# A change to a kernel

A Trainium2 kernel in Tile for eight cores. Each change is traced through the code before it is run; then its result is given, and at the end why.

## The kernel

This version passes the check below. Parts that the changes do not touch are left out, as marked.

~~~python
import ml_dtypes
import numpy as np
import concourse.bass as bass
from concourse import mybir
from concourse.libnrt import PhysicalAddress, get_dma_mask_from_physical, logical_to_physical_core_id
BF = mybir.dt.bfloat16
F32 = mybir.dt.float32
U32 = mybir.dt.uint32
U16 = mybir.dt.uint16
I32 = mybir.dt.int32
AF = mybir.ActivationFunctionType
OP = mybir.AluOpType
AX = mybir.AxisListType
POOL = mybir.EngineType.Pool
def input_shard_spec():
    ab = ("core_a", "core_b")
    return {"x": (ab, "hbm", None), "ctx_1024": (ab, None, None), "condB_tau": (ab,), "fside_BxS2_0": (ab, None)}
def make_consts():
# ... lines 19 to 23 left out
    parts["i15"] = np.tile(np.arange(16)[None, :], (128, 1))
# ... lines 25 to 29 left out
    parts["i128"] = np.tile(p[None, :], (128, 1))
# ... lines 31 to 34 left out
    return np.concatenate(list(parts.values()), axis=1).astype(ml_dtypes.bfloat16), cols
def kernel(tc, ins, outs):
    nc = tc.nc
    out = outs[0][:, :, :].flatten_outer_dims()
    X = lambda n: ins["L0_xcond_" + n]
# ... lines 40 to 43 left out
    NB = 15
    with tc.sbuf_pool(name="w", bufs=1) as W, tc.sbuf_pool(name="t", bufs=2) as T, tc.psum_pool(name="ps", bufs=8) as PS:
        def psa():
            return PS.tile([128, 512], F32, name="pa")
        def psat():
            return PS.tile([128, 1024], BF, name="pa")
        def ps2(n):
            return psa()[:].rearrange("p (a b) -> p a b", a=n)
        v, sc, po, te = nc.vector, nc.scalar, nc.gpsimd, nc.tensor
# ... lines 53 to 59 left out
        xin = W.tile([128, 4, 512], BF, name="xin")
        xd = ins["x"][:, :, :].flatten_outer_dims().rearrange("(c p) d -> p c d", p=128)
        ctxn = W.tile([64, 512], BF, name="ctxn")
        wn = {n: W.tile([128, 4, 512], BF, name="n" + n) for n in ("Wk", "Wq", "Wv", "Wo")}
        wT = {n: W.tile([128, 4, 512], BF, name="t" + n) for n in ("Wk", "Wq", "Wv", "Wo")}
# ... lines 65 to 68 left out
        brow = W.tile([12, 128], BF, name="brow")
        bvr = W.tile([1, 512], BF, name="bvr")
        bor = W.tile([128, 512], BF, name="bor")
        taub = W.tile([128, 1], BF, name="taub")
        dl = W.tile([1, 64], BF, name="dl")
        gaten = W.tile([8, 512], BF, name="gaten")
# ... lines 75 to 77 left out
        shd = W.tile([128, 4, 512], BF, name="shd")
# ... lines 79 to 82 left out
        with nc.allow_non_contiguous_dma(reason="small"):
# ... lines 84 to 86 left out
            nc.scalar.dma_start(out=taub[:], in_=ins["condB_tau"][:].partition_broadcast(128))
            half("Wk", 1)
            nc.scalar.dma_start(out=brow[4:8, :], in_=X("bk")[:].rearrange("(a b) -> a b", b=128))
            nc.scalar.dma_start(out=brow[0:4, :], in_=X("bq")[:].rearrange("(a b) -> a b", b=128))
            nc.sync.dma_start(out=xin[:, 0:2], in_=xd[:, 0:2])
            half("Wq", 0)
            half("Wq", 1)
            nc.sync.dma_start(out=xin[:, 2:4], in_=xd[:, 2:4])
            po.dma_start(out=brow[8:12, :], in_=G("sh_up_b")[:].rearrange("(a b) -> a b", b=128))
            po.dma_start(out=dl[:], in_=ins["fside_BxS2_0"][:, :])
            po.dma_start(out=bvr[:], in_=X("bv")[:].unsqueeze(0))
            ldw(nc.sync, wn["Wv"][:], X("Wv")[:, :])
            ldw(nc.sync, wn["Wo"][:], X("Wo")[:, :])
            po.dma_start(out=bor[:], in_=X("bo")[:].partition_broadcast(128))
            po.dma_start(out=gaten[:], in_=G("gate_w")[:, :])
            ldw(nc.sync, shu[:], G("sh_up_w")[:, :])
            ldw(nc.sync, shd[:], G("sh_down_w")[:, :])
            po.dma_start(out=cs[:, c1:], in_=cst_d[:, c1:])
            po.dma_start(out=db9[0:8, :], in_=G("down_b")[:, :])
            po.dma_start(out=db9[8:9, :], in_=G("sh_down_b")[:].unsqueeze(0))
            po.dma_start(out=upb[:], in_=G("up_b")[:, :])
        for e in range(8):
# ... lines 109 to 114 stand in the diff
        i512 = W.tile([128, 512], U16, name="i512")
        po.iota(i512[:], [[1, 512]], base=0, channel_multiplier=0)
        eps = W.tile([128, 1], F32, name="eps")
        v.memset(eps[:], 1e-5)
        combT = W.tile([9, 512], BF, name="combT")
        v.memset(combT[:], 1.0)
        vbd = W.tile([128, 8, 66], BF, name="vbd")
        v.memset(vbd[:], 0.0)
        for h in range(2):
            v.memset(vbd[64 * h:64 * h + 64, :, 33 * h + 32:33 * h + 33], 1.0)
        s32 = float(1.0 / np.sqrt(np.float32(32.0)))
        st = [dict() for _ in range(4)]
        x2 = W.tile([128, 4, 512], F32, name="x2")
        xb = x2
        xn2T = W.tile([128, 512, 4], BF, name="xn2T")
        xg = W.tile([128, NB * 128, 4], BF, name="xg")
        zi = W.tile([128, 8], U16, name="zi")
        po.memset(zi[:], 0)
        po.memset(xn2T[:, 0:48, :], 0.0)
        po.indirect_copy(xg[:, 0:48], xn2T[:, 0:48], zi[:, 0:3], i_know_this_is_slow=True)
        xf = xg[:].rearrange("p t k -> p (t k)")
        aP = [xf[:, 512 * i:512 * i + 512] for i in range(4)]
# ... lines 137 to 426 stand in the diff
        v.tensor_reduce(den[:], d9[:, :, 0:8], axis=AX.X, op=OP.add)
        v.scalar_tensor_tensor(den[:].unsqueeze(2), den[:].unsqueeze(2), 1e-20, d9[:, :, 8:9], op0=OP.mult, op1=OP.add)
        v.tensor_scalar(den[:], den[:], 1.0, None, op0=OP.add)
        wk = W.tile([128, 2, 4], F32, name="wk")
        v.reciprocal(wk[:, 0], den[:])
        tt(wk[:, 1].unsqueeze(2), wk[:, 0].unsqueeze(2), d9[:, :, 8:9], OP.mult)
# ... lines 433 to 439 stand in the diff
        v.tensor_copy(Lw[:], wp_[:, 0, 0:NB])
        cm = W.tile([128, 2, 4, 8], BF, name="cm")
        tt(cm[:], OH[:], wk[:].unsqueeze(3).broadcast_to([128, 2, 4, 8]), OP.mult)
        cmb = W.tile([128, 4, 8], BF, name="cmb")
        tt(cmb[:], cm[:, 0], cm[:, 1], OP.add)
        ctq = psat()
# ... lines 446 to 453 stand in the diff
        eoi = W.tile([1, 8], I32, name="eoi")
        v.tensor_copy(eoi[:, 0:7], eo[0:1, :])
        pc32 = W.tile([128, 1], F32, name="pc32")
        v.tensor_copy(pc32[:], K["pc"])
        OB = W.tile([8, 16], BF, name="OB")
        v.tensor_copy(OB[:, 0:8], ident[0:8, 0:8])
        v.tensor_scalar(OB[:, 8:15], eo[0:8, :], pc32[0:8, 0:1], None, op0=OP.is_equal)
        ubp = ps2(2)
        for hc in range(4):
            te.matmul(ubp[:, 0, hc * 16:hc * 16 + 15], lhsT=upb[:, hc * 128:(hc + 1) * 128], rhs=OB[:, 0:15], start=True, stop=True)
        ub = W.tile([128, 4, NB], F32, name="ub")
        v.tensor_copy(ub[:], ubp[:, 0, 0:64].rearrange("p (a b) -> p a b", b=16)[:, :, 0:NB])
        ye = [wT[("Wk", "Wq", "Wv", "Wo")[b // 4]][:, b % 4] for b in range(NB)]
        Cb = [wn[("Wk", "Wq", "Wv", "Wo")[b // 4]][:, b % 4] for b in range(NB)]
        regs = {}
        hts = {}
        def e_up(b):
            if b >= 8:
                regs[b] = te.value_load(eoi[0:1, b - 8:b - 7], min_val=0, max_val=7)
            up = psa()
            for hc in range(4):
# ... lines 475 to 483 left out
            sc.activation(hT[:], hb[:], AF.Silu)
            hts[b] = hT
            v.tensor_scalar(Cb[b], i512[:], Lt[:, b:b + 1], Lw[:, b:b + 1], op0=OP.is_equal, op1=OP.mult)
        def e_dn(b):
            dp = psa()
            for k in range(4):
# ... lines 490 to 493 left out
                te.matmul(dp[:], lhsT=hts[b][:, k], rhs=w_, start=k == 0, stop=k == 3)
            sc.copy(ye[b], dp[:])
        for b in range(NB):
# ... lines 497 to 499 left out
        e_dn(NB - 1)
        mine = [shu[:, c] for c in range(4)]
        for c in range(4):
            ac = acc[c]
            te.matmul(ac[:], lhsT=combT[:, c * 128:(c + 1) * 128], rhs=db9[:], start=False, stop=False)
# ... lines 505 to 511 stand in the diff
            for arm in tc.SwitchCoreId([POOL]):
                base = arm.logical - arm.logical % 8
                rank = arm.logical % 8
                dst = PhysicalAddress.from_phys(logical_to_physical_core_id(base, arm.node_id_4), node_id=arm.node_id_4)
                mask = get_dma_mask_from_physical(int(arm) % 128, dst.phys)
                if rank:
                    for c in range(4):
                        cc.remote_dma(every[c][:, rank - 1], mine[c], remote_sem=sems[c], pid=dst.pnc, routing_id=dst.rid, dma_engine_mask=mask)
                else:
                    cc.wait_entry_barrier(synchronizes=[])
                    n = sum(bin(get_dma_mask_from_physical(logical_to_physical_core_id(base + r, arm.node_id_4), dst.phys)).count("1") for r in range(1, 8))
# ... lines 523 to 528 stand in the diff
~~~

## The check

Each version is built for the chip and then run in the instruction-level simulator with its race detector on. The run must end, and the outputs must be finite and agree with the reference within bounds. A version can fail by a data race, a semaphore race, a deadlock, NaN or inf, wrong values, a read of memory that it has not written, or a refusal by the build. The simulator fills memory that was never written with NaN and refuses most reads of bytes that still belong to an earlier tile. Tile gives a tile its slot at its first write; tiles of one tag take their slots in the order in which the code first writes them, while other ready work may be reordered; a deadlock over slots is found when the kernel is built. The race detector takes semaphore waits and drains, with what follows from them, as order. Queue order serves between TensorE's matmuls and transposes, except in the row-tile case below; on another engine it does not order a compute instruction's write after an earlier compute instruction's read, whatever the distance. It also counts as data races, when nothing orders them, two engines on one PSUM bank and 32-partition quadrant, reads included; two matmuls from different row tiles of one tiling mode into one bank and quadrant; and two Pool instructions in which different Q7 cores both read or both write the same 16 partitions, the cores being counted from each operand's start partition. A wait on an engine's compute instruction covers its earlier compute instructions. Most reads of SBUF or PSUM bytes last written under another tensor's name are refused, padding included.

## Change 1, to the kernel above

~~~diff
--- before.py
+++ after.py
@@ -109,6 +109,7 @@
             ldw(nc.sync, upA[:, e], G("up_w")[e])
             ldw(nc.sync, dnA[:, e], G("down_w")[e])
         pid = nc.sync.partition_id()
+        pid_a = nc.scalar.partition_id()
         K = {n: cs[:, a:b] for n, (a, b) in cols.items()}
         ident = K["ident"]
         ones = K["ones"][0:1, :]
@@ -137,290 +138,355 @@
         aPT = [xf[:, 2048 + 512 * i:2560 + 512 * i].rearrange("p (a b) -> p a b", a=4) for i in range(4)]
         aqT = [xf[:, 4096 + 512 * i:4608 + 512 * i].rearrange("p (a b) -> p a b", a=4) for i in range(4)]
         aOT = [xf[:, 6144 + 512 * i:6656 + 512 * i].rearrange("p (a b) -> p a b", a=4) for i in range(2)]
-        def ln_stats(src, tag):
-            s6 = T.tile([128, 6], F32, name="s6" + tag)
-            v.bn_stats(s6[:], src)
-            mv = T.tile([128, 2], F32, name="mv" + tag, bufs=4)
-            v.bn_aggr(mv[:], s6[:])
-            return mv
-        def ln_rs(mv, tag):
-            rs = T.tile([128, 1], F32, name="rs" + tag, bufs=4)
-            sc.activation(rs[:], mv[:, 1:2], AF.Ln, bias=eps[:, 0:1])
-            sc.activation(rs[:], rs[:], AF.Exp, scale=-0.5)
-            return rs
-        def ln_x(src, mv, rs, tag):
-            o = T.tile([128, 512], BF, name="xn" + tag)
-            v.tensor_scalar(o[:], src, mv[:, 0:1], rs[:, 0:1], op0=OP.subtract, op1=OP.mult)
-            return o
-        def s_ln(c):
-            mv = ln_stats(xin[:, c], "a")
-            rs = ln_rs(mv, "a")
-            st[c]["xn"] = ln_x(xin[:, c], mv, rs, "a")
-            if c == 3:
-                v.tensor_copy(x2[:, :, 0:1], rs[:].unsqueeze(1).broadcast_to([128, 4, 1]))
-        def s_tr(c):
-            tp = psat()
-            for k in range(4):
-                te.transpose(tp[:, k * 128:(k + 1) * 128], st[c]["xn"][:, k * 128:(k + 1) * 128], ident)
-            xnT = T.tile([128, 4, 128], BF, name="xnT")
-            sc.copy(xnT[:], tp[:, 0:512].rearrange("p (a b) -> p a b", a=4))
-            st[c]["xnT"] = xnT
-        def s_q(c):
-            qp = psa()
-            for j in range(4):
-                for k in range(4):
-                    te.matmul(qp[:, j * 128:(j + 1) * 128], lhsT=wT["Wq"][:, k, j * 128:(j + 1) * 128], rhs=st[c]["xnT"][:, k], start=k == 0, stop=k == 3)
-            qT = aqT[c]
-            v.tensor_tensor(qT, qp[:].rearrange("p (a b) -> p a b", a=4), bT[:, 0:4].unsqueeze(2).broadcast_to([128, 4, 128]), op=OP.add)
-            st[c]["qT"] = qT
-        def s_sc(c, h):
-            sp = psa()
-            te.matmul(sp[:].rearrange("p (a b) -> p a b", b=64), lhsT=K["ones"], rhs=dls[:].unsqueeze(1).broadcast_to([128, 8, 64]), start=True, stop=False)
-            for jj in range(2):
-                j = 2 * h + jj
-                te.matmul(sp[:, jj * 256:(jj + 1) * 256], lhsT=st[c]["qT"][:, j], rhs=kbd[:, j].rearrange("p a b -> p (a b)"), start=False, stop=jj == 1)
-            mx = T.tile([128, 8], BF, name="mx", bufs=4)
-            v.tensor_reduce(mx[:], sp[:].rearrange("p (h k) -> p h k", k=64), axis=AX.X, op=OP.max)
-            st[c]["s%d" % h] = (sp, mx)
         mTs = [W.tile([128, 128], BF, name=f"mT{i}") for i in range(4)]
         for i in range(4):
             po.memset(mTs[i][:], 0.0)
         dls = W.tile([128, 64], BF, name="dls")
         po.memset(dls[:], 0.0)
-        def s_mx(c, h):
-            sp, mx = st[c]["s%d" % h]
-            tp = psat()
-            te.transpose(tp[0:8, 0:128], mx[:], ident)
-            mT = mTs[(2 * c + h) % 4]
-            v.tensor_copy(mT[0:8, :], tp[0:8, 0:128])
-            st[c]["m%d" % h] = (sp, mT)
-        def s_ex(c, h):
-            sp, mT = st[c]["m%d" % h]
-            te.matmul(sp[:], lhsT=mT[:], rhs=E8[:].rearrange("p a b -> p (a b)"), start=False, stop=True, skip_group_check=True)
-            P = aP[(2 * c + h) % 4]
-            sc.activation(P, sp[:], AF.Exp)
-            st[c]["P%d" % h] = P
-        def s_pt(c, h):
-            tp = psat()
+        every = [W.tile([128, 7, 512], BF, name=f"every{c}") for c in range(4)]
+        ops, order = {}, []
+        def op(name, eng, dur, deps, fn, rel=0.0, ps=(), tail=0.0):
+            ops[name] = dict(n=name, e=eng, d=dur, deps=list(deps), fn=fn, rel=rel, ps=list(ps), tail=tail)
+            order.append(name)
+        D = {}
+        ctxT = W.tile([128, 4, 2, 64], BF, name="ctxT")
+        E8 = W.tile([128, 8, 64], BF, name="E8")
+        taus = W.tile([128, 1], F32, name="taus")
+        bT = W.tile([128, 12], F32, name="bT")
+        bks = W.tile([128, 4], F32, name="bks")
+        kT = W.tile([128, 4, 64], BF, name="kT")
+        kbd = W.tile([128, 4, 4, 64], BF, name="kbd")
+        gateT = W.tile([128, 4, 8], BF, name="gateT")
+        def f_ctx():
+            D["ctp"] = psat()
+            for k in range(4):
+                te.transpose(D["ctp"][:, k * 64:(k + 1) * 64], ctxn[:, k * 128:(k + 1) * 128], ident[0:64, 0:64])
+        op("ctx", "P", .3, [], f_ctx, 11.5, ["ctp"])
+        op("ctxe", "A", .48, ["ctx"], lambda: sc.copy(ctxT[:], D["ctp"][:, 0:256].rearrange("p (k m) -> p k m", k=4).unsqueeze(2).broadcast_to([128, 4, 2, 64])), ps=["ctp"])
+        op("E8", "V", .34, [], lambda: v.tensor_scalar(E8[:], ident[:, 0:8].unsqueeze(2).broadcast_to([128, 8, 64]), -1.0, None, op0=OP.mult), 10.85)
+        op("taus", "V", .07, [], lambda: v.tensor_scalar(taus[:], taub[:], s32, None, op0=OP.mult), 12.4)
+        def f_btp():
+            D["btp"] = psat()
+            te.transpose(D["btp"][:, 0:8], brow[0:8, :], ident[0:8, 0:8])
+        op("btp", "P", .1, [], f_btp, 14.3, ["btp"])
+        op("bT", "V", .1, ["btp"], lambda: v.tensor_copy(bT[:, 0:8], D["btp"][:, 0:8]), ps=["btp"])
+        op("bks", "V", .13, ["bT", "taus"], lambda: v.tensor_scalar(bks[:], bT[:, 4:8], taus[:, 0:1], None, op0=OP.mult))
+        op("dls", "V", .1, [], lambda: v.tensor_scalar(dls[0:1, :], dl[:], s32, None, op0=OP.mult), 14.0)
+        def wtr(n, h, eng, rel):
+            key = n + str(h)
+            def f():
+                D[key] = psat()
+                for k in range(4):
+                    for kk in range(2):
+                        te.transpose(D[key][:, k * 256 + kk * 128: k * 256 + kk * 128 + 128], wn[n][:, 2 * h + kk, k * 128:(k + 1) * 128], ident)
+            def g():
+                o = wT[n][:, :, 256 * h:256 * h + 256]
+                i = D[key][:].rearrange("p (a b) -> p a b", a=4)
+                v.tensor_copy(o, i) if eng == "V" else sc.copy(o, i)
+            op(key, "P", .53, [], f, rel, [key])
+            op(key + "e", eng, .6 if eng == "V" else .9, [key], g, ps=[key])
+        wtr("Wk", 0, "A", 12.3)
+        wtr("Wk", 1, "V", 13.15)
+        wtr("Wq", 0, "A", 14.8)
+        wtr("Wq", 1, "V", 16.0)
+        wtr("Wv", 0, "A", 18.8)
+        wtr("Wv", 1, "V", 18.8)
+        wtr("Wo", 0, "A", 20.4)
+        wtr("Wo", 1, "V", 20.4)
+        def f_kp(jh):
+            if jh == 0:
+                D["kp0"] = psa()
+            else:
+                D["kp1"] = psa()
+            kp = D["kp%d" % jh]
+            for jj in range(2):
+                j = 2 * jh + jj
+                for k in range(4):
+                    te.matmul(kp[:, jj * 64:(jj + 1) * 64], lhsT=wT["Wk"][:, k, j * 128:(j + 1) * 128], rhs=ctxT[:, k, 0, :], start=k == 0, stop=k == 3)
+        def f_kT(jh):
+            js = slice(2 * jh, 2 * jh + 2)
+            v.scalar_tensor_tensor(kT[:, js], D["kp%d" % jh][:, 0:128].rearrange("p (j m) -> p j m", j=2), taus[:, 0:1], bks[:, js].unsqueeze(2).broadcast_to([128, 2, 64]), op0=OP.mult, op1=OP.add)
+        def f_kbd(jh):
+            js = slice(2 * jh, 2 * jh + 2)
+            v.tensor_tensor(kbd[:, js], kT[:, js].unsqueeze(2).broadcast_to([128, 2, 4, 64]), K["hm"].unsqueeze(1).unsqueeze(3).broadcast_to([128, 2, 4, 64]), op=OP.mult)
+        for jh in range(2):
+            op("kp%d" % jh, "P", .3, ["Wk%de" % jh, "ctxe"], lambda jh=jh: f_kp(jh), ps=["kp%d" % jh])
+            op("kT%d" % jh, "V", .26, ["kp%d" % jh, "bks"], lambda jh=jh: f_kT(jh), ps=["kp%d" % jh])
+            op("kbd%d" % jh, "V", .6, ["kT%d" % jh], lambda jh=jh: f_kbd(jh))
+        def f_vp():
+            D["vp"] = psa()
+            te.matmul(D["vp"][:], lhsT=ones, rhs=bvr[:], start=True, stop=False)
+            for k in range(4):
+                te.matmul(D["vp"][:], lhsT=ctxT[:, k].rearrange("p a b -> p (a b)"), rhs=wT["Wv"][:, k], start=False, stop=k == 3)
+        op("vp", "P", 1.45, ["Wv0e", "Wv1e"], f_vp, 14.0, ps=["vp"])
+        def f_vb(h):
+            vv = D["vp"][:].rearrange("p (a h d) -> p a h d", h=2, d=32)
+            v.tensor_copy(vbd[64 * h:64 * h + 64, :, 33 * h:33 * h + 32], vv[64 * h:64 * h + 64, :, h, :])
+        op("vb0", "V", .33, ["vp"], lambda: f_vb(0), ps=["vp"])
+        op("vb1", "V", .33, ["vp"], lambda: f_vb(1), ps=["vp"])
+        def f_gt():
+            D["gtp"] = psat()
+            for k in range(4):
+                te.transpose(D["gtp"][:, k * 8:(k + 1) * 8], gaten[:, k * 128:(k + 1) * 128], ident[0:8, 0:8])
+            te.transpose(D["gtp"][:, 32:44], brow[:], ident[0:12, 0:12])
+        op("gt", "P", .2, [], f_gt, 17.0, ps=["gtp"])
+        def f_gt2():
+            v.tensor_copy(gateT[:], D["gtp"][:, 0:32].rearrange("p (k m) -> p k m", k=4))
+            v.tensor_copy(bT[:, 8:12], D["gtp"][:, 40:44])
+        op("gte", "V", .15, ["gt"], f_gt2, ps=["gtp"])
+        def lnops(c, tag, src, deps, rel):
+            s6 = T.tile([128, 6], F32, name="s6" + tag, bufs=4)
+            mv = T.tile([128, 2], F32, name="mv" + tag, bufs=4)
+            rs = T.tile([128, 1], F32, name="rs" + tag, bufs=4)
+            o = every["ab".index(tag)][:, c]
+            p = f"{tag}{c}"
+            op(p + "bn", "V", .6, deps, lambda: v.bn_stats(s6[:], src), rel)
+            op(p + "ag", "V", .07, [p + "bn"], lambda: v.bn_aggr(mv[:], s6[:]))
+            op(p + "ln", "A", .19, [p + "ag"], lambda: sc.activation(rs[:], mv[:, 1:2], AF.Ln, bias=eps[:, 0:1]))
+            op(p + "rs", "A", .09, [p + "ln"], lambda: sc.activation(rs[:], rs[:], AF.Exp, scale=-0.5))
+            op(p + "xn", "V", .32 if tag == "a" else .46, [p + "rs"], lambda: v.tensor_scalar(o, src, mv[:, 0:1], rs[:, 0:1], op0=OP.subtract, op1=OP.mult))
+            return o, rs
+        def tr4(key, src):
+            D[key] = psat()
+            for k in range(4):
+                te.transpose(D[key][:, k * 128:(k + 1) * 128], src[:, k * 128:(k + 1) * 128], ident)
+        v4 = lambda key: D[key][:, 0:512].rearrange("p (a b) -> p a b", a=4)
+        def f_q(c):
+            D[f"qp{c}"] = psa()
+            for j in range(4):
+                for k in range(4):
+                    te.matmul(D[f"qp{c}"][:, j * 128:(j + 1) * 128], lhsT=wT["Wq"][:, k, j * 128:(j + 1) * 128], rhs=xnT[c][:, k], start=k == 0, stop=k == 3)
+        xnT = [every[2][:, c].rearrange("p (a b) -> p a b", a=4) for c in range(4)]
+        for c in range(4):
+            xn, rs = lnops(c, "a", xin[:, c], [], (13.95, 13.95, 16.8, 16.8)[c])
+            if c == 3:
+                def f_tag(rs=rs):
+                    v.tensor_copy(x2[:, :, 0:1], rs[:].unsqueeze(1).broadcast_to([128, 4, 1]))
+                    for i in range(4):
+                        po.tensor_tensor(xb[:, i], xin[:, i], bor[:], op=OP.add)
+                op("x2tag", "V", .07, ["a3rs"], f_tag)
+            op(f"tr{c}", "P", .26, [f"a{c}xn"], lambda c=c, xn=xn: tr4(f"tr{c}", xn), ps=[f"tr{c}"])
+            op(f"tre{c}", "A", .48, [f"tr{c}"], lambda c=c: sc.copy(xnT[c], v4(f"tr{c}")), ps=[f"tr{c}"])
+            op(f"q{c}", "P", 1.06, [f"tre{c}", "Wq0e", "Wq1e"], lambda c=c: f_q(c), ps=[f"qp{c}"])
+            op(f"qe{c}", "V", .6, [f"q{c}", "bT"], lambda c=c: v.tensor_tensor(aqT[c], D[f"qp{c}"][:].rearrange("p (a b) -> p a b", a=4), bT[:, 0:4].unsqueeze(2).broadcast_to([128, 4, 128]), op=OP.add), ps=[f"qp{c}"])
+        def f_sc(c, h, u):
+            sp = D[f"sp{u}"] = psa()
+            te.matmul(sp[:].rearrange("p (a b) -> p a b", b=64), lhsT=K["ones"], rhs=dls[:].unsqueeze(1).broadcast_to([128, 8, 64]), start=True, stop=False)
+            for jj in range(2):
+                j = 2 * h + jj
+                te.matmul(sp[:, jj * 256:(jj + 1) * 256], lhsT=aqT[c][:, j], rhs=kbd[:, j].rearrange("p a b -> p (a b)"), start=False, stop=jj == 1)
+        def f_mx(u, mx):
+            D[f"mt{u}"] = psat()
+            te.transpose(D[f"mt{u}"][0:8, 0:128], mx[:], ident)
+        def f_pv(u, h):
+            D[f"pv{u}"] = psa()
             for i in range(4):
-                te.transpose(tp[:, i * 128:(i + 1) * 128], st[c]["P%d" % h][:, i * 128:(i + 1) * 128], ident)
-            PT = aPT[(2 * c + h) % 4]
-            sc.copy(PT, tp[:, 0:512].rearrange("p (a b) -> p a b", a=4))
-            st[c]["t%d" % h] = PT
-        def s_pv(c, h):
-            PT = st[c]["t%d" % h]
-            pv = psa()
-            for i in range(4):
-                te.matmul(pv[:, i * 66:i * 66 + 66], lhsT=PT[:, i], rhs=vbd[:, 4 * h + i], start=True, stop=True)
-            ov = pv[:, 0:264].rearrange("p (h d) -> p h d", d=33)
-            rc = T.tile([128, 8], F32, name="rc")
-            v.reciprocal(rc[:], ov[:, :, 32])
-            if h == 0:
-                st[c]["O"] = T.tile([128, 2, 8, 32], BF, name="O")
-            v.tensor_tensor(st[c]["O"][:, h], ov[:, :, 0:32], rc[:].unsqueeze(2).broadcast_to([128, 8, 32]), op=OP.mult)
-        def s_ot(c):
-            po.tensor_tensor(xb[:, c], xin[:, c], bor[:], op=OP.add)
-            tp = psat()
-            for k in range(4):
-                te.transpose(tp[:, k * 128:(k + 1) * 128], st[c]["O"][:].rearrange("p a b d -> p (a b d)")[:, k * 128:(k + 1) * 128], ident)
-            OT = aOT[c % 2]
-            sc.copy(OT, tp[:, 0:512].rearrange("p (a b) -> p a b", a=4))
-            st[c]["OT"] = OT
-        def s_wo(c):
-            wp = psa()
-            for k in range(4):
-                te.matmul(wp[:], lhsT=st[c]["OT"][:, k], rhs=wT["Wo"][:, k], start=k == 0, stop=k == 3)
-            v.tensor_tensor(x2[:, c], wp[:], xb[:, c], op=OP.add)
-            mv = ln_stats(x2[:, c], "b")
-            rs = ln_rs(mv, "b")
-            st[c]["xn2"] = ln_x(x2[:, c], mv, rs, "b")
+                te.matmul(D[f"pv{u}"][:, i * 66:i * 66 + 66], lhsT=aPT[u % 4][:, i], rhs=vbd[:, 4 * h + i], start=True, stop=True)
+        def f_o(u, h, rc, O):
+            ov = D[f"pv{u}"][:, 0:264].rearrange("p (h d) -> p h d", d=33)
+            v.tensor_tensor(O[:, h], ov[:, :, 0:32], rc[:].unsqueeze(2).broadcast_to([128, 8, 32]), op=OP.mult)
+        aO = [every[3][:, c].rearrange("p (a b d) -> p a b d", a=2, b=8) for c in range(4)]
+        for u in range(8):
+            c, h = u // 2, u % 2
+            mx = T.tile([128, 8], BF, name="mx", bufs=8)
+            rc = T.tile([128, 8], F32, name="rc", bufs=8)
+            old = u - 4
+            op(f"sc{u}", "P", .5, [f"qe{c}", f"kbd{h}", "dls"] + ([f"exp{old}"] if old >= 0 else []), lambda c=c, h=h, u=u: f_sc(c, h, u), ps=[f"sp{u}"])
+            op(f"red{u}", "V", .6, [f"sc{u}"], lambda u=u, mx=mx: v.tensor_reduce(mx[:], D[f"sp{u}"][:].rearrange("p (h k) -> p h k", k=64), axis=AX.X, op=OP.max), ps=[f"sp{u}"])
+            op(f"mx{u}", "P", .1, [f"red{u}"], lambda u=u, mx=mx: f_mx(u, mx), ps=[f"mt{u}"])
+            op(f"mT{u}", "V", .13, [f"mx{u}"] + ([f"ex{old}"] if old >= 0 else []), lambda u=u: v.tensor_copy(mTs[u % 4][0:8, :], D[f"mt{u}"][0:8, 0:128]), ps=[f"mt{u}"])
+            op(f"ex{u}", "P", .27, [f"mT{u}", "E8"], lambda u=u: te.matmul(D[f"sp{u}"][:], lhsT=mTs[u % 4][:], rhs=E8[:].rearrange("p a b -> p (a b)"), start=False, stop=True, skip_group_check=True), ps=[f"sp{u}"])
+            op(f"exp{u}", "A", .48, [f"ex{u}"] + ([f"pt{old}"] if old >= 0 else []), lambda u=u: sc.activation(aP[u % 4], D[f"sp{u}"][:], AF.Exp), ps=[f"sp{u}"])
+            op(f"pt{u}", "P", .26, [f"exp{u}"], lambda u=u: tr4(f"pt{u}", aP[u % 4]), ps=[f"pt{u}"])
+            op(f"pte{u}", "A", .48, [f"pt{u}"] + ([f"pv{old}"] if old >= 0 else []), lambda u=u: sc.copy(aPT[u % 4], v4(f"pt{u}")), ps=[f"pt{u}"])
+            op(f"pv{u}", "P", .15, [f"pte{u}", "vb0", "vb1"], lambda u=u, h=h: f_pv(u, h), ps=[f"pv{u}"])
+            op(f"rc{u}", "V", .12, [f"pv{u}"], lambda u=u, rc=rc: v.reciprocal(rc[:], D[f"pv{u}"][:, 0:264].rearrange("p (h d) -> p h d", d=33)[:, :, 32]), ps=[f"pv{u}"])
+            op(f"O{u}", "V", .34, [f"rc{u}"], lambda u=u, h=h, rc=rc, c=c: f_o(u, h, rc, aO[c]), ps=[f"pv{u}"])
+        def f_wo(c):
+            D[f"wo{c}"] = psa()
+            for k in range(4):
+                te.matmul(D[f"wo{c}"][:], lhsT=aOT[c % 2][:, k], rhs=wT["Wo"][:, k], start=k == 0, stop=k == 3)
+        def f_gate(c):
+            D[f"lp{c}"] = psa()
+            for k in range(4):
+                te.matmul(D[f"lp{c}"][:, 0:8], lhsT=xn2T[:, c * 128:(c + 1) * 128, k], rhs=gateT[:, k], start=k == 0, stop=k == 3)
         lg = W.tile([128, 4, 8], F32, name="lg")
         m8 = W.tile([128, 4, 8], F32, name="m8")
         ix = W.tile([128, 4, 8], U32, name="ix")
         hTs = xin[:].rearrange("p c (a b) -> p c a b", a=4)
-        def s_tr2(c):
-            tp = psat()
-            for k in range(4):
-                te.transpose(tp[:, k * 128:(k + 1) * 128], st[c]["xn2"][:, k * 128:(k + 1) * 128], ident)
-            sc.copy(xn2T[:, c * 128:(c + 1) * 128, :].rearrange("p t k -> p k t"), tp[:, 0:512].rearrange("p (a b) -> p a b", a=4))
-        def s_gate(c):
-            lp = psa()
-            for k in range(4):
-                te.matmul(lp[:, 0:8], lhsT=xn2T[:, c * 128:(c + 1) * 128, k], rhs=gateT[:, k], start=k == 0, stop=k == 3)
-            v.tensor_copy(lg[:, c], lp[:, 0:8])
-            v.max(m8[:, c], lg[:, c])
-            v.max_index(ix[:, c], m8[:, c], lg[:, c])
-        def s_su(c):
-            up = psa()
+        for c in range(4):
+            op(f"ot{c}", "P", .26, [f"O{2 * c}", f"O{2 * c + 1}"], lambda c=c: tr4(f"ot{c}", aO[c].rearrange("p a b d -> p (a b d)")), ps=[f"ot{c}"])
+            op(f"ote{c}", "A", .48, [f"ot{c}"] + ([f"wo{c - 2}"] if c >= 2 else []), lambda c=c: sc.copy(aOT[c % 2], v4(f"ot{c}")), ps=[f"ot{c}"])
+            op(f"wo{c}", "P", 1.06, [f"ote{c}", "Wo0e", "Wo1e"], lambda c=c: f_wo(c), ps=[f"wo{c}"])
+            op(f"x2{c}", "V", .6, [f"wo{c}", "x2tag"], lambda c=c: v.tensor_tensor(x2[:, c], D[f"wo{c}"][:], xb[:, c], op=OP.add), 24.0 + c, ps=[f"wo{c}"])
+            xn, rs = lnops(c, "b", x2[:, c], [f"x2{c}"], 0)
+            op(f"tb{c}", "P", .26, [f"b{c}xn"], lambda c=c, xn=xn: tr4(f"tb{c}", xn), ps=[f"tb{c}"])
+            op(f"tbe{c}", "A", .48, [f"tb{c}"], lambda c=c: sc.copy(xn2T[:, c * 128:(c + 1) * 128, :].rearrange("p t k -> p k t"), v4(f"tb{c}")), ps=[f"tb{c}"])
+            op(f"gate{c}", "P", .1, [f"tbe{c}", "gte"], lambda c=c: f_gate(c), ps=[f"lp{c}"])
+            op(f"lg{c}", "V", .07, [f"gate{c}"], lambda c=c: v.tensor_copy(lg[:, c], D[f"lp{c}"][:, 0:8]), ps=[f"lp{c}"])
+            op(f"m8{c}", "V", .08, [f"lg{c}"], lambda c=c: v.max(m8[:, c], lg[:, c]))
+            op(f"ix{c}", "V", .08, [f"m8{c}"], lambda c=c: v.max_index(ix[:, c], m8[:, c], lg[:, c]))
+        def f_su(c):
+            up = D[f"su{c}"] = psa()
             for hc in range(4):
                 for k in range(4):
                     te.matmul(up[:, hc * 128:(hc + 1) * 128], lhsT=shu[:, k, hc * 128:(hc + 1) * 128], rhs=xn2T[:, c * 128:(c + 1) * 128, k], start=k == 0, stop=k == 3)
+        def f_sub(c):
             for hc in range(4):
-                sc.activation(hTs[:, c, hc], up[:, hc * 128:(hc + 1) * 128], AF.Identity, bias=bT[:, 8 + hc:9 + hc])
-        def wtrans(n, engs):
-            for h in range(2):
-                tp = psat()
-                for k in range(4):
-                    for kk in range(2):
-                        te.transpose(tp[:, k * 256 + kk * 128: k * 256 + kk * 128 + 128], wn[n][:, 2 * h + kk, k * 128:(k + 1) * 128], ident)
-                o = wT[n][:, :, 256 * h:256 * h + 256]
-                i = tp[:].rearrange("p (a b) -> p a b", a=4)
-                if engs[h] == "v":
-                    v.tensor_copy(o, i)
-                else:
-                    sc.copy(o, i)
-        ctp = psat()
-        for k in range(4):
-            te.transpose(ctp[:, k * 64:(k + 1) * 64], ctxn[:, k * 128:(k + 1) * 128], ident[0:64, 0:64])
-        ctxT = W.tile([128, 4, 2, 64], BF, name="ctxT")
-        sc.copy(ctxT[:], ctp[:, 0:256].rearrange("p (k m) -> p k m", k=4).unsqueeze(2).broadcast_to([128, 4, 2, 64]))
-        E8 = W.tile([128, 8, 64], BF, name="E8")
-        v.tensor_scalar(E8[:], ident[:, 0:8].unsqueeze(2).broadcast_to([128, 8, 64]), -1.0, None, op0=OP.mult)
-        wtrans("Wk", "sv")
-        s_ln(0)
-        s_ln(1)
-        taus = W.tile([128, 1], F32, name="taus")
-        v.tensor_scalar(taus[:], taub[:], s32, None, op0=OP.mult)
-        btp = psat()
-        te.transpose(btp[:, 0:8], brow[0:8, :], ident[0:8, 0:8])
-        bT = W.tile([128, 12], F32, name="bT")
-        v.tensor_copy(bT[:, 0:8], btp[:, 0:8])
-        bks = W.tile([128, 4], F32, name="bks")
-        v.tensor_scalar(bks[:], bT[:, 4:8], taus[:, 0:1], None, op0=OP.mult)
-        v.tensor_scalar(dls[0:1, :], dl[:], s32, None, op0=OP.mult)
-        kp = psa()
-        kT = W.tile([128, 4, 64], BF, name="kT")
-        kbd = W.tile([128, 4, 4, 64], BF, name="kbd")
-        for jh in range(2):
-            for j in range(2 * jh, 2 * jh + 2):
-                for k in range(4):
-                    te.matmul(kp[:, j * 64:(j + 1) * 64], lhsT=wT["Wk"][:, k, j * 128:(j + 1) * 128], rhs=ctxT[:, k, 0, :], start=k == 0, stop=k == 3)
-            js = slice(2 * jh, 2 * jh + 2)
-            v.scalar_tensor_tensor(kT[:, js], kp[:, jh * 128:jh * 128 + 128].rearrange("p (j m) -> p j m", j=2), taus[:, 0:1], bks[:, js].unsqueeze(2).broadcast_to([128, 2, 64]), op0=OP.mult, op1=OP.add)
-            v.tensor_tensor(kbd[:, js], kT[:, js].unsqueeze(2).broadcast_to([128, 2, 4, 64]), K["hm"].unsqueeze(1).unsqueeze(3).broadcast_to([128, 2, 4, 64]), op=OP.mult)
-        s_tr(0)
-        wtrans("Wq", "sv")
-        s_q(0)
-        s_tr(1)
-        s_q(1)
-        def setup_v1():
-            wtrans("Wv", "sv")
-        def setup_v2():
-            vp = psa()
-            te.matmul(vp[:], lhsT=ones, rhs=bvr[:], start=True, stop=False)
-            for k in range(4):
-                te.matmul(vp[:], lhsT=ctxT[:, k].rearrange("p a b -> p (a b)"), rhs=wT["Wv"][:, k], start=False, stop=k == 3)
-            vv = vp[:].rearrange("p (a h d) -> p a h d", h=2, d=32)
-            v.tensor_copy(vbd[0:64, :, 0:32], vv[0:64, :, 0, :])
-            v.tensor_copy(vbd[64:128, :, 33:65], vv[64:128, :, 1, :])
-        def setup_g():
-            gtp = psat()
-            for k in range(4):
-                te.transpose(gtp[:, k * 8:(k + 1) * 8], gaten[:, k * 128:(k + 1) * 128], ident[0:8, 0:8])
-            te.transpose(gtp[:, 32:44], brow[:], ident[0:12, 0:12])
-            v.tensor_copy(gateT[:], gtp[:, 0:32].rearrange("p (k m) -> p k m", k=4))
-            v.tensor_copy(bT[:, 8:12], gtp[:, 40:44])
-        gateT = W.tile([128, 4, 8], BF, name="gateT")
-        for t in range(19):
-            for d, f in ((0, s_sc), (1, s_mx), (2, s_ex), (3, s_pt), (4, s_pv), (5, s_ot), (6, s_wo), (8, s_tr2), (9, s_gate), (10, s_su)):
-                u = t - d
-                if u < 0 or u > 7:
-                    continue
-                if d >= 5:
-                    if u % 2:
-                        f(u // 2)
-                else:
-                    f(u // 2, u % 2)
-            if t == 0:
-                s_ln(2)
-                s_tr(2)
-                setup_v1()
-            if t == 1:
-                s_q(2)
-            if t == 2:
-                s_ln(3)
-                s_tr(3)
-                setup_v2()
-            if t == 3:
-                s_q(3)
-                setup_g()
-            if t == 4:
-                wtrans("Wo", "sv")
+                sc.activation(hTs[:, c, hc], D[f"su{c}"][:, hc * 128:(hc + 1) * 128], AF.Identity, bias=bT[:, 8 + hc:9 + hc])
+        def f_sd(c):
+            acc[c] = psa()
+            for k in range(4):
+                te.matmul(acc[c][:], lhsT=hTs[:, c, k], rhs=shd[:, k], start=k == 0, stop=False)
+        acc = [None] * 4
+        def tt(o, a, b, op_):
+            v.tensor_tensor(o, a, b, op=op_)
+        i8 = K["i15"][:, 0:8]
+        ixf = W.tile([128, 2, 4], F32, name="ixf")
+        OH = W.tile([128, 2, 4, 8], BF, name="OH")
+        M = W.tile([128, 4, 8], BF, name="M")
+        Mc = W.tile([128, 4, 8], BF, name="Mc")
+        pk = W.tile([128, 2, 4, 8], F32, name="pk")
+        pos2 = W.tile([128, 2, 4], F32, name="pos2")
+        q3 = W.tile([128, 2, 4, 3], F32, name="q3")
+        q = W.tile([128, 2, 4], F32, name="q")
+        ri = W.tile([128, 2, 4], F32, name="ri")
+        R = W.tile([128, 2, 4, 128], BF, name="R")
+        Rf = R[:].rearrange("p k c r -> p (k c) r")
+        thr = W.tile([128, 2, 4], F32, name="thr")
+        nv4 = W.tile([128, 8, 4], F32, name="nv4")
+        for i in range(3):
+            po.memset(thr[:, 0, i:i + 1], 128.0 * (i + 1) - 0.5)
+            po.memset(thr[:, 1, i:i + 1], 128.0 * (i + 1) + 0.5)
+        po.memset(nv4[:, :, 3:4], -1.0)
         d9 = W.tile([128, 4, 10], F32, name="d9")
-        v.tensor_tensor(d9[:, :, 0:8], lg[:], m8[:, :, 0:1].broadcast_to([128, 4, 8]), op=OP.subtract)
-        v.tensor_tensor(d9[:, :, 8:9], m8[:, :, 1:2], m8[:, :, 0:1], op=OP.subtract)
-        sc.activation(d9[:, :, 0:9], d9[:, :, 0:9], AF.Exp)
-        zb = W.tile([128, 1], F32, name="zb")
-        sc.activation(zb[:], d9[:, 0, 0:1], AF.Copy, scale=0.0)
-        acc = []
-        for c in range(4):
-            sc.activation(hTs[:, c], hTs[:, c], AF.Silu, bias=zb[:, 0:1])
-            acc.append(psa())
-            for k in range(4):
-                te.matmul(acc[c][:], lhsT=hTs[:, c, k], rhs=shd[:, k], start=k == 0, stop=False)
-        def tt(o, a, b, op):
-            v.tensor_tensor(o, a, b, op=op)
-        ixf = W.tile([128, 2, 4], F32, name="ixf")
-        v.tensor_copy(ixf[:], ix[:, :, 0:2].rearrange("p c k -> p k c"))
-        i8 = K["i15"][:, 0:8]
-        OH = W.tile([128, 2, 4, 8], BF, name="OH")
-        tt(OH[:], i8.unsqueeze(1).unsqueeze(1).broadcast_to([128, 2, 4, 8]), ixf[:].unsqueeze(3).broadcast_to([128, 2, 4, 8]), OP.is_equal)
-        M = W.tile([128, 4, 8], BF, name="M")
-        tt(M[:], OH[:, 0], OH[:, 1], OP.add)
-        rp = ps2(2)
-        pos = rp[:, 0, 0:32].rearrange("p (c e) -> p c e", e=8)
-        tot = rp[:, 1, 0:8]
-        te.matmul(rp[:, 0, 0:32], lhsT=K["U"], rhs=M[:].rearrange("p c e -> p (c e)"), start=True, stop=False)
-        for c in range(3):
-            te.matmul(pos[:, c + 1:4], lhsT=K["ones"], rhs=M[:, c].unsqueeze(1).broadcast_to([128, 3 - c, 8]), start=False, stop=c == 2)
-        for c in range(4):
-            te.matmul(tot, lhsT=K["ones"], rhs=M[:, c], start=c == 0, stop=c == 3)
-        pk = W.tile([128, 2, 4, 8], F32, name="pk")
-        tt(pk[:], OH[:], pos.unsqueeze(1).broadcast_to([128, 2, 4, 8]), OP.mult)
-        pos2 = W.tile([128, 2, 4], F32, name="pos2")
-        v.tensor_reduce(pos2[:], pk[:], axis=AX.X, op=OP.add)
+        adj = W.tile([128, 9], F32, name="adj")
+        v.memset(adj[:, 0:1], 7.0)
         nov = W.tile([128, 8], F32, name="nov")
-        v.tensor_scalar(nov[:], tot, 128.5, None, op0=OP.is_ge)
-        v.scalar_tensor_tensor(nov[:], tot, 256.5, nov[:], op0=OP.is_ge, op1=OP.add)
-        v.scalar_tensor_tensor(nov[:], tot, 384.5, nov[:], op0=OP.is_ge, op1=OP.add)
-        ove = W.tile([128, 8], F32, name="ove")
-        v.tensor_tensor_scan(ove[:], K["ones"][:, 0:8], nov[:], 0.0, op0=OP.mult, op1=OP.add)
-        adj = W.tile([128, 8], F32, name="adj")
-        v.scalar_tensor_tensor(adj[:], ove[:], 7.0, nov[:], op0=OP.add, op1=OP.subtract)
-        tt(adj[:], adj[:], i8, OP.subtract)
         ak = W.tile([128, 2, 4, 8], F32, name="ak")
-        tt(ak[:], OH[:], adj[:].unsqueeze(1).unsqueeze(1).broadcast_to([128, 2, 4, 8]), OP.mult)
         adj2 = W.tile([128, 2, 4], F32, name="adj2")
-        v.tensor_reduce(adj2[:], ak[:], axis=AX.X, op=OP.add)
-        q = W.tile([128, 2, 4], F32, name="q")
-        v.tensor_scalar(q[:], pos2[:], 127.5, None, op0=OP.is_ge)
+        b0 = W.tile([128, 2, 4], F32, name="b0")
         bi = W.tile([128, 2, 4], F32, name="bi")
-        tt(bi[:], q[:], adj2[:], OP.mult)
-        tt(bi[:], bi[:], ixf[:], OP.add)
-        v.scalar_tensor_tensor(q[:], pos2[:], 255.5, q[:], op0=OP.is_ge, op1=OP.add)
-        v.scalar_tensor_tensor(q[:], pos2[:], 383.5, q[:], op0=OP.is_ge, op1=OP.add)
-        tt(bi[:], bi[:], q[:], OP.add)
-        ri = W.tile([128, 2, 4], F32, name="ri")
-        v.scalar_tensor_tensor(ri[:], q[:], -128.0, pos2[:], op0=OP.mult, op1=OP.add)
-        R = W.tile([128, 8, 128], BF, name="R")
-        tt(R[:], K["i128"].unsqueeze(1).broadcast_to([128, 8, 128]), ri[:].rearrange("p k c -> p (k c)").unsqueeze(2).broadcast_to([128, 8, 128]), OP.is_equal)
         A = W.tile([128, 8, NB], BF, name="A")
-        tt(A[:], K["i15"][:, 0:NB].unsqueeze(1).broadcast_to([128, 8, NB]), bi[:].rearrange("p k c -> p (k c)").unsqueeze(2).broadcast_to([128, 8, NB]), OP.is_equal)
         V = W.tile([128, 8, 3, NB], BF, name="V")
-        tt(V[:, :, 0].rearrange("p (k c) b -> p k c b", k=2), A[:].rearrange("p (k c) b -> p k c b", k=2), K["i15"][:, 0:4].unsqueeze(1).unsqueeze(3).broadcast_to([128, 2, 4, NB]), OP.mult)
-        tt(V[:, :, 1], A[:], K["pc"].unsqueeze(2).broadcast_to([128, 8, NB]), OP.mult)
-        lp_ = ps2(2)
-        for i in range(8):
-            te.matmul(lp_[:, 0, 0:2 * NB], lhsT=R[:, i], rhs=V[:, i, 0:2].rearrange("p a b -> p (a b)"), start=i == 0, stop=i == 7)
+        LS = W.tile([128, 2, NB, 8], BF, name="LS")
+        idx = W.tile([128, NB * 8], U16, name="idx")
         L = W.tile([128, 2, NB], F32, name="L")
-        v.tensor_copy(L[:], lp_[:, 0, 0:2 * NB].rearrange("p (a b) -> p a b", a=2))
-        LS = W.tile([128, 2, NB, 8], BF, name="LS")
-        tt(LS[:], L[:].unsqueeze(3).broadcast_to([128, 2, NB, 8]), K["gm"].unsqueeze(1).unsqueeze(1).broadcast_to([128, 2, NB, 8]), OP.mult)
-        ip = ps2(2)
-        te.matmul(ip[:, 0, 0:NB * 8], lhsT=K["S1"], rhs=LS[:, 0].rearrange("p b j -> p (b j)"), start=True, stop=False)
-        te.matmul(ip[:, 0, 0:NB * 8], lhsT=K["S0"], rhs=LS[:, 1].rearrange("p b j -> p (b j)"), start=False, stop=True)
-        idx = W.tile([128, NB * 8], U16, name="idx")
-        v.tensor_copy(idx[:], ip[:, 0, 0:NB * 8])
+        def f_pos(c):
+            if c == 0:
+                D["rp"] = ps2(2)
+            rp = D["rp"]
+            pos = rp[:, 0, 8 * c:8 * c + 8]
+            if c:
+                te.matmul(pos, lhsT=K["ones"], rhs=(M if c == 1 else Mc)[:, c - 1], start=True, stop=False)
+            te.matmul(pos, lhsT=K["U"], rhs=M[:, c], start=c == 0, stop=True)
+            if c == 3:
+                te.matmul(rp[:, 1, 0:8], lhsT=K["ones"], rhs=Mc[:, 2], start=True, stop=False)
+                te.matmul(rp[:, 1, 0:8], lhsT=K["ones"], rhs=M[:, 3], start=False, stop=True)
+        pos_ = lambda c: D["rp"][:, 0, 8 * c:8 * c + 8].unsqueeze(1).broadcast_to([128, 2, 8])
+        for c in range(4):
+            op(f"ixf{c}", "V", .07, [f"ix{c}"], lambda c=c: v.tensor_copy(ixf[:, :, c], ix[:, c, 0:2]))
+            op(f"OH{c}", "V", .09, [f"ixf{c}"], lambda c=c: tt(OH[:, :, c], i8.unsqueeze(1).broadcast_to([128, 2, 8]), ixf[:, :, c:c + 1].broadcast_to([128, 2, 8]), OP.is_equal))
+            op(f"M{c}", "V", .07, [f"OH{c}"], lambda c=c: tt(M[:, c], OH[:, 0, c], OH[:, 1, c], OP.add))
+            prev = [] if c == 0 else ["M0"] if c == 1 else [f"Mc{c - 1}"]
+            if c in (1, 2):
+                op(f"Mc{c}", "V", .07, [f"M{c}"] + prev, lambda c=c: tt(Mc[:, c], (M if c == 1 else Mc)[:, c - 1], M[:, c], OP.add))
+            op(f"pos{c}", "P", .12, [f"M{c}"] + prev, lambda c=c: f_pos(c), 20.0, ps=["rp"])
+            op(f"pk{c}", "V", .09, [f"pos{c}"], lambda c=c: tt(pk[:, :, c], OH[:, :, c], pos_(c), OP.mult), ps=["rp"])
+            op(f"p2{c}", "V", .09, [f"pk{c}"], lambda c=c: v.tensor_reduce(pos2[:, :, c], pk[:, :, c], axis=AX.X, op=OP.add))
+            op(f"q3{c}", "V", .07, [f"p2{c}"], lambda c=c: tt(q3[:, :, c], pos2[:, :, c:c + 1].broadcast_to([128, 2, 3]), thr[:, 0, 0:3].unsqueeze(1).broadcast_to([128, 2, 3]), OP.is_ge))
+            op(f"qr{c}", "V", .07, [f"q3{c}"], lambda c=c: v.tensor_reduce(q[:, :, c], q3[:, :, c], axis=AX.X, op=OP.add))
+            op(f"ri{c}", "V", .07, [f"qr{c}"], lambda c=c: v.scalar_tensor_tensor(ri[:, :, c], q[:, :, c], -128.0, pos2[:, :, c], op0=OP.mult, op1=OP.add))
+            for k in range(2):
+                op(f"R{c}{k}", "V", .16, [f"ri{c}"], lambda c=c, k=k: v.tensor_scalar(R[:, k, c], K["i128"], ri[:, k, c:c + 1], None, op0=OP.is_equal))
+        op("nvc", "V", .09, ["pos3"], lambda: tt(nv4[:, :, 0:3], D["rp"][:, 1, 0:8].unsqueeze(2).broadcast_to([128, 8, 3]), thr[:, 1, 0:3].unsqueeze(1).broadcast_to([128, 8, 3]), OP.is_ge), ps=["rp"])
+        op("nov", "V", .1, ["nvc"], lambda: v.tensor_reduce(nov[:], nv4[:], axis=AX.X, op=OP.add))
+        op("adj", "V", .07, ["nov"], lambda: v.tensor_tensor_scan(adj[:, 1:9], K["ones"][:, 0:8], nov[:], 7.0, op0=OP.mult, op1=OP.add))
+        op("ak", "V", .14, ["adj"], lambda: tt(ak[:], OH[:], adj[:, 0:8].unsqueeze(1).unsqueeze(1).broadcast_to([128, 2, 4, 8]), OP.mult))
+        op("adj2", "V", .14, ["ak"], lambda: v.tensor_reduce(adj2[:], ak[:], axis=AX.X, op=OP.add))
+        op("b0", "V", .08, ["qr0", "qr1", "qr2", "qr3"], lambda: tt(b0[:], q[:], ixf[:], OP.add))
+        op("bi1", "V", .08, ["adj2", "qr0", "qr1", "qr2", "qr3"], lambda: v.scalar_tensor_tensor(bi[:], q[:], 0.5, adj2[:], op0=OP.is_ge, op1=OP.mult))
+        op("bi", "V", .08, ["bi1", "b0"], lambda: tt(bi[:], bi[:], b0[:], OP.add))
+        op("A", "V", .19, ["bi"], lambda: tt(A[:], K["i15"][:, 0:NB].unsqueeze(1).broadcast_to([128, 8, NB]), bi[:].rearrange("p k c -> p (k c)").unsqueeze(2).broadcast_to([128, 8, NB]), OP.is_equal))
+        op("V0", "V", .19, ["A"], lambda: tt(V[:, :, 0].rearrange("p (k c) b -> p k c b", k=2), A[:].rearrange("p (k c) b -> p k c b", k=2), K["i15"][:, 0:4].unsqueeze(1).unsqueeze(3).broadcast_to([128, 2, 4, NB]), OP.mult))
+        op("V1", "V", .19, ["A"], lambda: tt(V[:, :, 1], A[:], K["pc"].unsqueeze(2).broadcast_to([128, 8, NB]), OP.mult))
+        def f_list():
+            D["lst"] = ps2(2)
+            for i in range(8):
+                te.matmul(D["lst"][:, 0, 0:2 * NB], lhsT=Rf[:, i], rhs=V[:, i, 0:2].rearrange("p a b -> p (a b)"), start=i == 0, stop=i == 7)
+        lst = lambda: D["lst"][:, 0, 0:2 * NB].rearrange("p (a b) -> p a b", a=2)
+        op("list", "P", .3, ["V0", "V1"] + [f"R{c}{k}" for c in range(4) for k in range(2)], f_list, ps=["lst"])
+        op("LS", "V", .32, ["list"], lambda: tt(LS[:], lst().unsqueeze(3).broadcast_to([128, 2, NB, 8]), K["gm"].unsqueeze(1).unsqueeze(1).broadcast_to([128, 2, NB, 8]), OP.mult), ps=["lst"])
+        def f_ip():
+            D["ip"] = psa()
+            te.matmul(D["ip"][:, 0:NB * 8], lhsT=K["S1"], rhs=LS[:, 0].rearrange("p b j -> p (b j)"), start=True, stop=False)
+            te.matmul(D["ip"][:, 0:NB * 8], lhsT=K["S0"], rhs=LS[:, 1].rearrange("p b j -> p (b j)"), start=False, stop=True)
+        op("ip", "P", .2, ["LS"], f_ip, ps=["ip"])
+        op("idx", "V", .19, ["ip"], lambda: v.tensor_copy(idx[:], D["ip"][:, 0:NB * 8]), ps=["ip"], tail=4.0)
+        op("L", "V", .1, ["list", "idx"], lambda: v.tensor_copy(L[:], lst()), ps=["lst"])
+        op("d9a", "V", .1, ["ix0", "ix1", "ix2", "ix3"], lambda: tt(d9[:, :, 0:8], lg[:], m8[:, :, 0:1].broadcast_to([128, 4, 8]), OP.subtract))
+        op("d9b", "V", .08, ["ix0", "ix1", "ix2", "ix3"], lambda: tt(d9[:, :, 8:9], m8[:, :, 1:2], m8[:, :, 0:1], OP.subtract))
+        op("d9e", "A", .12, ["d9a", "d9b"], lambda: sc.activation(d9[:, :, 0:9], d9[:, :, 0:9], AF.Exp), tail=3.0)
+        for c in range(4):
+            op(f"su{c}", "P", 1.06, [f"tbe{c}"], lambda c=c: f_su(c), 22.0, ps=[f"su{c}"], tail=(4 - c) * .3)
+            op(f"sub{c}", "A", 1.0, [f"su{c}", "gte"], lambda c=c: f_sub(c), ps=[f"su{c}"])
+            op(f"sil{c}", "A", .52 if c else 1.8, [f"sub{c}", "d9e"], lambda c=c: sc.activation(hTs[:, c], hTs[:, c], AF.Silu))
+            op(f"sd{c}", "P", 1.06, [f"sil{c}"], lambda c=c: f_sd(c), 24.0, ps=[f"acc{c}"])
+        def schedule():
+            succ = {n: [] for n in ops}
+            for n, o in ops.items():
+                for d in o["deps"]:
+                    succ[d].append(n)
+            psu = {}
+            for n in ops:
+                for k in ops[n]["ps"]:
+                    psu.setdefault(k, []).append(n)
+            lat = lambda a, b: (.06 if a == "P" else .12) if a == b else (.2 if a == "P" else .17)
+            cp = {}
+            def crit(n):
+                if n not in cp:
+                    o = ops[n]
+                    cp[n] = o["d"] + max([o["tail"]] + [lat(o["e"], ops[s_]["e"]) + crit(s_) for s_ in succ[n]])
+                return cp[n]
+            for n in ops:
+                crit(n)
+            free_t = {"P": 13.0, "V": 10.8, "A": 10.1}
+            end, left = {}, dict(ops)
+            live, res = {}, []
+            NS = 8
+            while left:
+                best = None
+                for slack in (2, 0):
+                    for n, o in left.items():
+                        if any(d not in end for d in o["deps"]):
+                            continue
+                        r = max([o["rel"], free_t[o["e"]]] + [end[d] + lat(ops[d]["e"], o["e"]) for d in o["deps"]])
+                        if [k for k in o["ps"] if k not in live]:
+                            lim = NS if cp[n] > 6 or n in ("list", "ip") else NS - slack
+                            busy = sorted(1e9 if e is None else e for e in live.values() if e is None or e > r)
+                            if len(busy) >= lim:
+                                r = max(r, busy[len(busy) - lim] + .2)
+                                if r > 1e8:
+                                    continue
+                        key = (round(r / (.3 if o["e"] == "P" else .15)), -cp[n], r)
+                        if best is None or key < best[0]:
+                            best = (key, n, r)
+                    if best:
+                        break
+                _, n, r = best
+                o = left.pop(n)
+                end[n] = r + o["d"]
+                free_t[o["e"]] = end[n]
+                for k in o["ps"]:
+                    live.setdefault(k, None)
+                    if all(m in end for m in psu[k]) and not k.startswith("acc"):
+                        live[k] = max(end[m] for m in psu[k])
+                res.append((r, n))
+            return [n for _, n in sorted(res)]
+        ET = mybir.EngineType
+        with tc.manual_schedule(engines={ET.PE, ET.DVE, ET.Activation}):
+            for n in schedule():
+                ops[n]["fn"]()
         for i in range(8):
             po.indirect_copy(xg[:, 240 * i:240 * i + 240], xn2T[:], idx[:, 15 * i:15 * i + 15], i_know_this_is_slow=True)
         den = W.tile([128, 4], F32, name="den")
@@ -433,7 +499,7 @@
         tt(V[:, :, 2], A[:], wk[:].rearrange("p k c -> p (k c)").unsqueeze(2).broadcast_to([128, 8, NB]), OP.mult)
         wp_ = ps2(2)
         for i in range(8):
-            te.matmul(wp_[:, 0, 0:NB], lhsT=R[:, i], rhs=V[:, i, 2], start=i == 0, stop=i == 7)
+            te.matmul(wp_[:, 0, 0:NB], lhsT=Rf[:, i], rhs=V[:, i, 2], start=i == 0, stop=i == 7)
         Lt = W.tile([128, NB], F32, name="Lt")
         v.scalar_tensor_tensor(Lt[:], L[:, 0], 128.0, L[:, 1], op0=OP.mult, op1=OP.add)
         Lw = W.tile([128, NB], F32, name="Lw")
@@ -446,8 +512,11 @@
         for c in range(4):
             te.transpose(ctq[0:8, c * 128:(c + 1) * 128], cmb[:, c], ident)
         v.tensor_copy(combT[0:8, :], ctq[0:8, 0:512])
+        c78 = W.tile([128, 7, 8], F32, name="c78")
+        tt(c78[:], K["i15"][:, 0:7].unsqueeze(2).broadcast_to([128, 7, 8]), i8.unsqueeze(1).broadcast_to([128, 7, 8]), OP.subtract)
+        v.tensor_scalar(c78[:], c78[:], 6.0, None, op0=OP.add)
         ec = W.tile([128, 7, 8], F32, name="ec")
-        tt(ec[:], ove[:].unsqueeze(1).broadcast_to([128, 7, 8]), K["i15"][:, 0:7].unsqueeze(2).broadcast_to([128, 7, 8]), OP.is_le)
+        tt(ec[:], adj[:, 1:9].unsqueeze(1).broadcast_to([128, 7, 8]), c78[:], OP.is_le)
         eo = W.tile([128, 7], F32, name="eo")
         v.tensor_reduce(eo[:], ec[:], axis=AX.X, op=OP.add)
         v.tensor_scalar(eo[:], eo[:], 7.0, None, op0=OP.min)
@@ -505,7 +574,6 @@
             for b in range(NB):
                 te.matmul(ac[:], lhsT=Cb[b][:, c * 128:(c + 1) * 128], rhs=ye[b], start=False, stop=b == NB - 1)
             v.tensor_tensor(mine[c], ac[:], x2[:, c], op=OP.add)
-        every = [W.tile([128, 7, 512], BF, name=f"every{c}") for c in range(4)]
         ov = out.rearrange("(r c p) d -> p c r d", p=128, c=4)
         with tc.collective(replica_groups=[list(range(8))], shared_outs=[e_[:] for e_ in every], sems=4) as cc:
             sems = cc.sems
@@ -523,6 +591,5 @@
                     for c in range(4):
                         cc.wait_inc(sems[c], n, acquire=[every[c][:]])
         for c in range(4):
-            nc.sync.dma_start(cond=(pid == 0), bounds_check="skip_entire_dma", out=ov[:, c, 0], in_=mine[c])
-        for c in range(4):
+            nc.scalar.dma_start(cond=(pid_a == 0), bounds_check="skip_entire_dma", out=ov[:, c, 0], in_=mine[c])
             nc.sync.dma_start(cond=(pid == 0), bounds_check="skip_entire_dma", out=ov[:, c, 1:8], in_=every[c][:])
~~~

### Trace

1. The hunks in order.
 - `pid_a = nc.scalar.partition_id()` adds a rank value on the Activation queue.
 - The staged `s_*` pipeline becomes a table `op(...)`. `schedule()` orders it, and it is emitted under `tc.manual_schedule` for PE, DVE and Activation.
 - `every` is made earlier and serves as scratch: `every[0]`/`[1]` for normalized rows, `[2]` for `xnT`, `[3]` for `aO`.
 - Routing arithmetic becomes per-chunk, with new `thr`, `nv4`, `q3`, `Mc`, `b0`, `c78`, and a nine-wide `adj`. `R` becomes 4-D with view `Rf`.
 - `ec` uses `adj` and `c78` in place of `ove`.
 - The late `every` allocation goes.
 - The `mine` output DMAs move to the Activation queue.

2. Does the emitted order respect data order? An op gets `r = max(... end[d] + lat ...)`, so it starts strictly after each listed dependency, and `sorted(res)` keeps that order. Only unlisted needs can break it.
 - `kp{jh}` reads columns 256·jh to 256·jh+255 of `wT["Wk"]`, which is exactly what `Wk{jh}e` writes.
 - `sc{u}` reads `kbd[:, 2h+jj]`, written by `kbd{h}`.
 - `vp` lists only `Wv0e, Wv1e` but reads `ctxT`. `ctx` is released at 11.5 with PE free from 13.0, and `ctxe` follows at about 14.6. `Wv0` is released at 18.8, so `vp` sorts well after `ctxe`.
 - `sub{c}` and `gate{c}` both list `gte`, which writes `bT[:, 8:12]` and `gateT`.
 The orders hold.

3. Are the ring buffers overwritten too soon? For u=0..3 nothing is old. For u=4, `mT4` lists `ex0`, `exp4` lists `pt0`, and `pte4` lists `pv0`. These are the readers of `mTs[0]`, `aP[0]` and `aPT[0]`. For u=7 the same holds with 3. `ote2` lists `wo0` for `aOT[0]`. The small T tiles have `bufs=4` with four tiles per tag (`s6a`, `mva`, `rsa`, and the b set), and `mx` and `rc` have `bufs=8` with eight tiles. No slot is reused. Closed.

4. Can the PSUM tag `pa` with 8 slots deadlock? A key opens at its first op. It is busy while some op in `psu[k]` lacks an end, or until its maximum end. A new tile needs fewer than 8 busy ones at r; otherwise r moves past an end plus .2. An op picked later with a smaller r counts already picked tiles as busy, so the bound also holds in sorted order. Every PSUM reader carries its key, among them `red`, `exp`, `rc`, `O`, `pk`, `nvc`, `LS`, `L`.
 Could all eight stay open waiting for a ninth? `sc{u}` needs `exp{u-4}`, so at most four `sp` are open. `rp` is one more. `acc` opens only after `d9e`, when all gates are done and the `sp` tiles are past. All other tiles close without opening another. A free slot remains, and `best` is not None. After the block four `acc` remain, as before.

5. Do accumulation bits or banks suffer? Under the Trainium skill (PSUM), a starting matmul clears the whole bank's bits on the 32-partition quadrants it writes, but not its data. In `rp`, chunk c's group is start/stop inside one function: c=0 is U·M0 alone; c=1 is ones·M0 then U·M1; c=3 is ones·Mc2 then U·M3, then the totals. No two groups are open together, so earlier columns keep their data. `ex{u}` adds with `start=False` into `sp{u}`, where only that tile's own group has set bits. The DVE read of `rp` beside a later PE write in that bank is serialized by the framework's bank-level tracking.

6. Is the new arithmetic equal? Thresholds 127.5, 255.5, 383.5 give the same q. `nv4`'s fourth column is -1, so `nov` is the old value minus 1. The scan from 7.0 gives adj[1+e] = 7 + ove[e] − (e+1), and adj[0]=7. Then adj[e] = 7 + exclusive sum − e, which equals the old `ove + 7 − nov − i8`. For e=0 it is 7; for e=7 it is the sum of the first seven. `bi` is (q≥0.5)·adj2 + q + ixf, as before. For `ec`: ove + 6 − e ≤ i − e + 6 is ove ≤ i. `Rf[:, i]` has i = 4k + c, matching V's order. Equal.

7. Are new operands legal and written first? `LS` and `nvc` each take one tensor from PSUM and the other from SBUF; the skill's limit is one PSUM input per VectorE instruction, so both fit. `adj[:, 0:1]`, `nv4[:, :, 3:4]` and both rows of `thr` are set before the block, and DVE reads of the Pool memsets get tracked waits. `sil{c}` drops the `zb` bias, whose job was to put Silu after the exponentials; `d9e` in its dependencies replaces it. `ove` has no remaining printed use.

8. Does the rebuilt residual path stay ordered? `x2tag` copies `rs` into `x2[:, :, 0:1]`, then four Pool adds overwrite `xb`. `x2{c}` lists `x2tag`, so it is emitted after them, and the cross-engine wait is tracked. `sub{c}` overwrites `xin` through `hTs` only through `su`←`tbe`←`b{c}xn`←`x2{c}`, after the Pool reads of that chunk. Pool operands all start at partition 0, so each core keeps its own 16 partitions. Closed.

9. Can peers write rank 0's `every` while it is still scratch? Senders reach `cc.remote_dma(every[c][:, rank - 1], mine[c], ...)` without a printed wait; only rank 0 prints `cc.wait_entry_barrier(synchronizes=[])`. `shared_outs` names all four tiles, and a collective's ready signals are what peers wait for. The scratch accesses are under the same tile names and precede the collective, so readiness can be tied to `tb3` and `ot3`. The printed lines do not show how the signal's dependencies are formed. Moreover, a sender's `mine` comes after its own whole expert phase, though time alone is no order. The final read of `every[c][:]` sees only remote bytes, awaited through `acquire`.

10. Output DMAs on the Activation queue use their own engine's value `pid_a`; destinations `ov[:, c, 0]` and `ov[:, c, 1:8]` are disjoint. Issue from ACT is plain HWDGE. The space sum shrinks: two-slot `xna`, `xnb`, `xnT` and `O` leave T, and the added tiles are small.

11. The calculations, ring reuse and PSUM slots hold. The riskiest new access is a remote write into `every`, used as scratch on rank 0, closed by `shared_outs=[e_[:] for e_ in every]` if its ready signal follows those uses. The forecast is a pass, with a data race on `every` as the main alternative.

Verdict before the run: it passes the check (chance of passing: 77 in 100).

### Result

The version passed the check.

## Why change 1 passed

A near version read memory that it had not written, or went out of bounds:

~~~text
concourse.bass_interp.WorkerFailure: Worker process crashed during simulation: 1 (exit code 1), 2 (exit code 1), 3 (exit code 1), 4 (exit code 1), 5 (exit code 1), 6 (exit code 1), 7 (exit code 1), 8 (exit code 1)
Worker 1 raised RuntimeError: Attempt to read data for sbuf tensor q_275 (id: 105) accessed memory that's partially uninitialized
(The other workers' errors are in this exception's `raised`, and on stderr.)
~~~

From that version to this one (the hunks that bear on the fault; 4 others are left out):

~~~diff
--- before.py
+++ after.py
@@ -401,6 +405,6 @@
         op("ak", "V", .14, ["adj"], lambda: tt(ak[:], OH[:], adj[:, 0:8].unsqueeze(1).unsqueeze(1).broadcast_to([128, 2, 4, 8]), OP.mult))
         op("adj2", "V", .14, ["ak"], lambda: v.tensor_reduce(adj2[:], ak[:], axis=AX.X, op=OP.add))
-        op("b0", "V", .08, ["qr3"], lambda: tt(b0[:], q[:], ixf[:], OP.add))
-        op("bi1", "V", .08, ["adj2", "qr3"], lambda: v.scalar_tensor_tensor(bi[:], q[:], 0.5, adj2[:], op0=OP.is_ge, op1=OP.mult))
+        op("b0", "V", .08, ["qr0", "qr1", "qr2", "qr3"], lambda: tt(b0[:], q[:], ixf[:], OP.add))
+        op("bi1", "V", .08, ["adj2", "qr0", "qr1", "qr2", "qr3"], lambda: v.scalar_tensor_tensor(bi[:], q[:], 0.5, adj2[:], op0=OP.is_ge, op1=OP.mult))
         op("bi", "V", .08, ["bi1", "b0"], lambda: tt(bi[:], bi[:], b0[:], OP.add))
         op("A", "V", .19, ["bi"], lambda: tt(A[:], K["i15"][:, 0:NB].unsqueeze(1).broadcast_to([128, 8, NB]), bi[:].rearrange("p k c -> p (k c)").unsqueeze(2).broadcast_to([128, 8, NB]), OP.is_equal))
~~~

The easiest place to break is the order that `schedule()` emits: it knows only the dependencies listed in each `op(...)`, and under `tc.manual_schedule` the engines follow that order.

`q` is filled by four separate ops: `qr{c}` writes only `q[:, :, c]`. `b0` and `bi1` read all of `q[:]`. Of these four, both listed only `"qr3"` in the near version. Nothing in the table chains `qr0`, `qr1` and `qr2` before `qr3`: `qr{c}` follows `q3{c}`, `p2{c}`, `pk{c}` and `pos{c}`, and the chain through `Mc{c}` joins the chunks only at `M` and `pos`. The choice by rounded time and critical path could therefore put a reader ahead of an earlier chunk's `qr`. The near run's message names `q_275` as partially uninitialized, which fits exactly: some columns written, others not. Which reader met it, `b0` or `bi1`, the message does not say; `b0` is likely, since `bi1` also waits for `adj2`.

Here both list `["qr0", "qr1", "qr2", "qr3"]` (with `adj2` for `bi1`), so `r` lies after all four ends and the sort keeps that. This rule comes from the code; the refusal of unwritten bytes comes from the check and the message.

On a chip. No chip run of this version is shown, and a pass in the simulator leaves that open.

The trace in hindsight. The forecast was right. Step 2 carries the method: "Only unlisted needs can break it". It tested `kp`, `sc`, `vp`, `sub` and `gate`, but never the lists of `b0` and `bi1`, the lines that decide. Step 6 checked only the values of `bi`.

Step 4 is false in "All other tiles close without opening another": the `lst` tile closes only with `L`, which lists `idx`, and `idx` needs `ip`, which opens a PSUM tile of its own.

Its conclusion stands: the version was built and run without a deadlock over slots.

The build settles step 4's slot count, and the pass settles the doubt of step 9 over remote writes into `every`, the latter in the simulator only. Step 9 rested on an unprinted forming of the ready signal.

To carry over. When a kernel is emitted from a hand-made dependency table, check each op that reads a whole tile against every op that writes a slice of it; listing the last slice's writer is not enough unless the table chains the others before it.
